# A change to a kernel

A Trainium2 kernel in raw Bass. Each change is traced through the code before it is run; then its result is given, and at the end why.

## The inputs

From the reference program:

~~~python
kernel_name = 'mk_conv_seq_d2_conv_nchw128_r4_f4dc82'
~~~

The reference program's inputs, by name, type and shape:

~~~text
x: float32 [32, 32, 16, 16]
L0_conv_ln1_w: float32 [32]
L0_conv_ln2_w: float32 [32]
L0_conv_dw_w: float32 [16, 1, 3, 3]
L0_conv_dw_b: float32 [16]
L0_conv_qkvl_w: float32 [32, 16, 1, 1]
L0_conv_qkvl_b: float32 [32]
L0_conv_fc1_w: float32 [128, 32, 1, 1]
L0_conv_fc1_b: float32 [128]
L0_conv_pos_w: float32 [128, 1, 3, 3]
L0_conv_pos_b: float32 [128]
L0_conv_fc2_w: float32 [32, 128, 1, 1]
L0_conv_fc2_b: float32 [32]
L1_conv_Wq: float32 [32, 32]
L1_conv_bq: float32 [32]
L1_conv_Wk: float32 [32, 32]
L1_conv_bk: float32 [32]
L1_conv_Wv: float32 [32, 32]
L1_conv_bv: float32 [32]
~~~

## The kernel

This version passes the check below. Parts that the changes do not touch are left out, as marked.

~~~python
from contextlib import ExitStack
import concourse.bass as bass
from concourse import mybir
ALU = mybir.AluOpType
ACT = mybir.ActivationFunctionType
F32 = mybir.dt.float32
AX_X = mybir.AxisListType.X
P = 128
C = 32
G = P // C
B = 32
SIDE = 16
NPIX = SIDE * SIDE
HALVES = 2
SLOTS = B // G
CHUNKS = SLOTS // 2
BANK = 512
C2, C4 = C // 2, C // 4
HID = 128
ROW = SIDE + 1
ROWS = SIDE + 2
IMAGE = ROWS * ROW
INNER = ROW + 1
CLASSES = 4
POOLED = NPIX // 4
QK = 2 * G * C4
LN_EPS = 1e-5
PROBS = 2
TAPS = [(dy, dx) for dy in (-1, 0, 1) for dx in (-1, 0, 1)]
CENTRE = 4
TAP_ORDER = [4, 0, 1, 2, 3, 5, 6, 7, 8]
LOW = (0, 1, 2, 3)
HIGH = (4, 5, 6, 7)
ON_DVE = 1
ON_PE = (0, 2, 3)
PIXEL_ORDER = (0, 2, 1, 3)
UNIT_ROWS = 2 * SIDE + 2
UNIT_STEPS = 2 * 9
def columns(sizes):
    at, out = 0, {}
    for name, n in sizes:
        out[name] = (at, at + n)
        at += n
    return out, at
FIRST_COLS, FIRST_N = columns([("centre", C), ("mean", C), ("ln1_w", 1), ("ln2_w", 1)])
SECOND_COLS, SECOND_N = columns([
    ("qk_w", QK), ("qk_keep", 1), ("qk_one", 1), ("attn_taps", 9 * C), ("attn_b", 1),
    ("pool", CLASSES * P), ("ident", C4), ("keep", C),
])
THIRD_COLS, THIRD_N = columns([
    ("fc1_w", HID), ("fc1_b", 1), ("taps", 9 * C), ("unit_taps", 9), ("pos_b", G), ("fc2_w", C), ("fc2_rot", G * C),
    ("fc2_b", 1), ("wq", C), ("wk", C), ("wv", P), ("bq", 1), ("bk", 1), ("bv", P),
])
def quadrant(q):
    return slice(C * q, C * (q + 1))
def rotated(g, t):
    return (g + t) % G
def build(nc, x_in, first_in, second_in, third_in, out):
    with ExitStack() as ctx:
        def sb(name, shape):
            return ctx.enter_context(nc.sbuf_tensor(name, shape, F32))
        def sem(name):
            return ctx.enter_context(nc.semaphore(name))
        ps = ctx.enter_context(nc.psum_tensor("ps", [P, 8, BANK], F32))
# ... lines 65 to 87 left out
        X = sb("X", [P, CHUNKS, BANK])
        v_tok = sb("v_tok", [P, SLOTS, 2 * P])
        prob = sb("prob", [P, PROBS * G, 2 * NPIX])
        smax = sb("smax", [P, SLOTS, 2 * G])
        row_sum = sb("row_sum", [P, SLOTS, 2 * G])
        row_inv = sb("row_inv", [P, SLOTS, 2 * G])
        def c1(name):
            return first[:, FIRST_COLS[name][0]:FIRST_COLS[name][1]]
        def c2(name):
            return second[:, SECOND_COLS[name][0]:SECOND_COLS[name][1]]
        def c3(name):
            return third[:, THIRD_COLS[name][0]:THIRD_COLS[name][1]]
        def slot(buf, s):
            return buf[:, s // 2, (s % 2) * NPIX:(s % 2 + 1) * NPIX]
        def slots(ap):
            return ap.rearrange("p (t n) -> p t n", n=NPIX)
        def in_rows(ap):
            return ap.rearrange("p (y s) -> p y s", s=SIDE)
        def padded(buf, first, n, tap):
            dy, dx = TAPS[tap]
            off = first * IMAGE + INNER + dy * ROW + dx
            return buf[:, off:off + n * IMAGE].rearrange("p (i y s) -> p i y s", i=n, s=ROW)[:, :, 0:SIDE, 0:SIDE]
        def inside(images, tap):
            dy, dx = TAPS[tap]
            return images[:, :, max(0, -dy):SIDE - max(0, dy), max(0, -dx):SIDE - max(0, dx)]
        def pixels(ap):
            return ap.rearrange("p (i y s) -> p i y s", y=SIDE, s=SIDE)
        def h_first(k, g):
            return (G * k + g) * 2
        def two(banks):
            lo, hi = banks
            return ps[:, lo:hi + 1:hi - lo, :]
        def pair(banks, k):
            return two(banks[2 * (k % 2):2 * (k % 2) + 2])[:, :, 0:NPIX]
        def acc_buf(k, g):
            return acc[:, G * (ON_PE.index(k) % 2) + g, :]
        def unit_buf(lo, hi):
            return unit[:, lo:hi, :].rearrange("p u (t n) -> p u t n", t=2)[:, :, :, 0:NPIX]
        def turn_of(k):
            return PIXEL_ORDER.index(k)
        def slot_turn(s):
            return 2 * turn_of(s // 2) + s % 2
        x_loaded = [sem(f"x_loaded{k}") for k in range(CHUNKS)]
# ... lines 131 to 142 left out
        attn_conv, attn_gelu, mixed, res1_ready = (
            sem("attn_conv"), sem("attn_gelu"), sem("mixed"), sem("res1_ready"))
        fc1_done, hid_gelu, conv_done, conv_gelu, unit_step, unit_gelu, fc2_done, X_ready = (
            sem("fc1_done"), sem("hid_gelu"), sem("conv_done"), sem("conv_gelu"), sem("unit_step"), sem("unit_gelu"), sem("fc2_done"), sem("X_ready"))
        q_proj, k_proj, q_ready, k_ready, v_proj, v_ready = (
            sem("q_proj"), sem("k_proj"), sem("q_ready"), sem("k_ready"), sem("v_proj"), sem("v_ready"))
        scores_done, max_ready, exp_done, v_scaled, av_done, y_ready, stored = (
            sem("scores_done"), sem("max_ready"), sem("exp_done"), sem("v_scaled"), sem("av_done"),
            sem("y_ready"), sem("stored"))
        dve_chain = sem("dve_chain")
        block = ctx.enter_context(nc.Block())
        @block.sync
        def _(sp):
            def load(k):
                sp.dma_start(x[:, k, :], x_in[:, k * BANK:(k + 1) * BANK]).then_inc(x_loaded[k], 16)
            load(0)
            load(1)
            sp.dma_start(second[:, :], second_in).then_inc(second_loaded, 16)
            load(2)
            load(3)
            sp.dma_start(third[:, :], third_in).then_inc(third_loaded, 16)
            for k in PIXEL_ORDER[:-1]:
                sp.wait_ge(y_ready, 2 * turn_of(k) + 2)
                sp.dma_start(out[:, k * BANK:(k + 1) * BANK], m[:, k, :]).then_inc(stored, 16)
            for s in range(SLOTS - 2, SLOTS):
                sp.wait_ge(y_ready, s + 1)
                sp.dma_start(out[:, s * NPIX:(s + 1) * NPIX], slot(m, s)).then_inc(stored, 16)
            sp.wait_ge(stored, 16 * (CHUNKS + 1))
        @block.gpsimd
        def _(pool):
            pool.memset(eps_col[:, :], LN_EPS).then_inc(eps_set, 1)
            images = hpad[:, h_first(ON_DVE, 0) * IMAGE:(h_first(ON_DVE, G) + 1) * IMAGE]
            rows = images[:, 0:2 * G * IMAGE].rearrange("p (i y s) -> p i y s", i=2 * G, s=ROW)
            below = images[:, IMAGE - ROW:IMAGE - ROW + 2 * G * IMAGE].rearrange("p (i c) -> p i c", i=2 * G)
            pool.memset(images[:, 0:ROW], 0.0).then_inc(unit_border_zeroed, 1)
            pool.memset(below[:, :, 0:2 * ROW], 0.0).then_inc(unit_border_zeroed, 1)
            pool.memset(rows[:, :, 1:SIDE + 1, 0:1], 0.0).then_inc(unit_border_zeroed, 1)
            pool.memset(kf[:, :, :], 0.0).then_inc(kf_zeroed, 1)
            pool.memset(att_blocks[:, :, :], 0.0).then_inc(blocks_zeroed, 1)
            pool.wait_ge(second_loaded, 16)
            pool.tensor_copy(mix_w[:, :, :], c2("keep").unsqueeze(1).to_broadcast([P, SLOTS, C])
                             ).then_inc(mix_preset, 1)
        @block.tensor
        def _(pe):
            def centre(ln, k, banks):
                for t in range(2):
                    s = 2 * k + t
                    for g in range(G):
                        last = pe.matmul(ps[quadrant(rotated(g, s)), banks[s % 4], 0:NPIX], c1("centre")[quadrant(g), :],
                                         slot((x, res1)[ln], s)[quadrant(g), :], start=True, stop=True)
                last.then_inc(centred[ln], 1)
            def variance(ln, k, banks):
                pe.wait_ge(squared[ln], k + 1)
                for t in range(2):
                    s = 2 * k + t
                    for g in range(G):
                        q = rotated(g, s)
                        last = pe.matmul(ps[quadrant(g), banks[s % 4], 0:NPIX], c1("mean")[quadrant(q), :],
                                         slot(swapped, s)[quadrant(q), :], start=True, stop=True)
                last.then_inc(var_ready[ln], 1)
            def qk(H, bank):
                for a in range(2):
                    k = 2 * H + a
                    pe.wait_ge(parity_split, CLASSES * (k + 1))
                    for cl in range(CLASSES):
                        at = (a * CLASSES + cl) * QK
                        last = pe.matmul(ps[:, bank, at:at + QK], parity[:, k, cl * P:(cl + 1) * P],
                                         c2("qk_w"), start=True, stop=True)
                last.then_inc(qk_proj, 1)
            def attn_conv_taps(H, lo, hi, banks):
                for i in range(lo, hi):
                    tap = TAP_ORDER[i]
                    for t in range(G):
                        s = G * H + t
                        for g in range(G):
                            last = pe.matmul(inside(pixels(ps[quadrant(rotated(g, s)), banks[t], 0:NPIX]), tap),
                                             c2("attn_taps")[quadrant(g), tap * C:(tap + 1) * C],
                                             inside(padded(npad[quadrant(g), :], s, 1, tap), tap),
                                             start=i == 0, stop=i == 8)
                if hi == 9:
                    last.then_inc(attn_conv, 1)
            def pool_queries(H, bank):
                pe.wait_ge(qk_gelu, H + 1)
                q_cols = qk_tok[:, H, :].rearrange("p (a k w d) -> p a k w d", a=2, k=CLASSES, w=2)
                for cl in range(CLASSES):
                    last = pe.matmul(ps[:, bank, 0:QK], c2("pool")[:, cl * P:(cl + 1) * P],
                                     q_cols[:, :, cl, 0, :], start=cl == 0, stop=cl == CLASSES - 1)
                last.then_inc(q_pooled, 1)
            def channel_scores(H, banks):
                pe.wait_ge(k_pooled, H + 1)
                pe.wait_ge(q_scaled, H + 1)
                for half in range(2):
                    rows = slice(POOLED * half, POOLED * (half + 1))
                    for a in range(2):
                        for g in range(G):
                            q = rotated(g, 2 * a + half)
                            last = pe.matmul(ps[quadrant(q), banks[half], a * C4:(a + 1) * C4],
                                             kf[rows, 2 * H + a, quadrant(g)],
                                             qf[rows, 2 * H + a, g * C4:(g + 1) * C4], start=True, stop=True)
                last.then_inc(att_scores, 1)
            def turn(H, bank):
                pe.wait_ge(att_placed, H + 1)
                for t in range(G):
                    for q in range(G):
                        last = pe.matmul(ps[quadrant(q), bank, t * C4:(t + 1) * C4],
                                         att_blocks[quadrant(q), H, t * C:(t + 1) * C],
                                         c2("ident")[quadrant(q), :], start=True, stop=True)
                last.then_inc(att_turned, 1)
            def mix(H, banks):
                pe.wait_ge(mix_ready, H + 1)
                pe.wait_ge(attn_gelu, 2 * H + 2)
                for t in range(G):
                    s = G * H + t
                    for g in range(G):
                        q = rotated(g, s)
                        last = pe.matmul(ps[quadrant(g), banks[t], 0:NPIX], mix_w[quadrant(q), s, :],
                                         slot(swapped, s)[quadrant(q), :],
                                         start=True, stop=True)
                last.then_inc(mixed, 1)
            def fc1(k, g, bank):
                pe.matmul(ps[:, bank, :], c3("fc1_w")[quadrant(g), :], m[quadrant(g), k, :],
                          start=True, stop=True).then_inc(fc1_done, 1)
            def fc1_all(k, banks):
                pe.wait_ge(normed[1], k + 1)
                for g in range(G):
                    fc1(k, g, banks[g])
            def conv_taps(k, lo, hi, banks):
                for i in range(lo, hi):
                    tap = TAP_ORDER[i]
                    for g in range(G):
                        for r in range(G):
                            last = pe.matmul(inside(pixels(ps[quadrant(rotated(r, g)), banks[g], :]), tap),
                                             c3("taps")[quadrant(r), tap * C:(tap + 1) * C],
                                             inside(padded(hpad[quadrant(r), :], h_first(k, g), 2, tap), tap),
                                             start=i == 0, stop=i == 8)
                if hi == 9:
                    last.then_inc(conv_done, 1)
            def fc2_hidden(k, bank):
                for g in range(G):
                    pe.matmul(ps[quadrant(g), bank, :], c3("fc2_w"), padded(hpad, h_first(k, g), 2, CENTRE),
                              start=True, stop=False)
            def fc2_hidden_slots(k, banks):
                for t in range(2):
                    for g in range(G):
                        pe.matmul(ps[quadrant(g), banks[t], 0:NPIX], c3("fc2_w"),
                                  padded(hpad, h_first(k, g) + t, 1, CENTRE), start=True, stop=False)
            def fc2_conv_slots(k, banks):
                for g in range(G):
                    pe.wait_ge(conv_gelu, G * ON_PE.index(k) + g + 1)
                    for t in range(2):
                        ins = pe.matmul(ps[quadrant(g), banks[t], 0:NPIX], c3("fc2_rot")[:, g * C:(g + 1) * C],
                                        acc_buf(k, g)[:, t * NPIX:(t + 1) * NPIX], start=False, stop=True)
                        if g == G - 1:
                            ins.then_inc(fc2_done, 1)
            def fc2_conv(k, bank):
                for g in range(G):
                    pe.wait_ge(conv_gelu, G * ON_PE.index(k) + g + 1)
                    last = pe.matmul(ps[quadrant(g), bank, :], c3("fc2_rot")[:, g * C:(g + 1) * C], acc_buf(k, g),
                                     start=False, stop=True)
                last.then_inc(fc2_done, 1)
            def fc2_units(k, bank):
                for g in range(G):
                    pe.wait_ge(unit_gelu, g // 2 + 1)
                    last = pe.matmul(ps[quadrant(g), bank, :], c3("fc2_w"), unit_buf(g, g + 1)[:, 0, :, :],
                                     start=False, stop=True)
                last.then_inc(fc2_done, 1)
            def project(w, s, bank):
                for g in range(G):
                    last = pe.matmul(ps[quadrant(rotated(g, s)), bank, 0:NPIX],
                                     c3(w)[quadrant(g), :], slot(X, s)[quadrant(g), :],
                                     start=True, stop=True)
                return last
            def queries(k, banks):
                pe.wait_ge(X_ready, turn_of(k) + 1)
                project("wq", 2 * k, banks[0])
                project("wq", 2 * k + 1, banks[1]).then_inc(q_proj, 1)
            def key_slot(s, bank):
                project("wk", s, bank).then_inc(k_proj, 1)
            def values(k, bank):
                pe.wait_ge(X_ready, turn_of(k) + 1)
                for t in range(2):
                    for jt in range(2):
                        at = (2 * t + jt) * P
                        last = pe.matmul(ps[:, bank, at:at + P], X[:, k, at:at + P], c3("wv"), start=True, stop=True)
                last.then_inc(v_proj, 1)
            def scores(s, quadrants, banks):
                for jt in range(2):
                    for q in quadrants:
                        last = pe.matmul(ps[:, banks[q], jt * NPIX:(jt + 1) * NPIX],
                                         slot(swapped, s)[quadrant(q), jt * P:(jt + 1) * P],
                                         slot(rstd, s)[quadrant(q), :], start=True, stop=True)
                last.then_inc(scores_done, 1)
            def weighted_values(s, bank):
                pe.wait_ge(v_scaled, slot_turn(s) + 1)
                for jt in range(2):
                    if s == SLOTS - 1 and jt == 1:
                        pe.wait_ge(v_scaled, slot_turn(s) + 2)
                    for g in range(G):
                        at = jt * P + g * C
                        last = pe.matmul(ps[quadrant(g), bank, 0:NPIX], v_tok[:, s, at:at + C],
                                         prob[:, G * (s % PROBS) + g, jt * NPIX:(jt + 1) * NPIX],
                                         start=jt == 0, stop=jt == 1)
                last.then_inc(av_done, 1)
            pe.wait_ge(first_loaded, 16)
            pe.wait_ge(x_loaded[0], 16)
            centre(0, 0, LOW)
            pe.wait_ge(x_loaded[1], 16)
            centre(0, 1, LOW)
            variance(0, 0, LOW)
            variance(0, 1, LOW)
            pe.wait_ge(x_loaded[2], 16)
            centre(0, 2, HIGH)
            pe.wait_ge(x_loaded[3], 16)
            centre(0, 3, HIGH)
            variance(0, 2, HIGH)
            variance(0, 3, HIGH)
            pe.wait_ge(second_loaded, 16)
            pe.wait_ge(normed[0], 4)
            attn_conv_taps(0, 0, 1, LOW)
            pe.wait_ge(log_ready[0], 3)
            qk(0, 4)
            attn_conv_taps(0, 1, 4, LOW)
            pool_queries(0, 5)
            attn_conv_taps(0, 4, 6, LOW)
            pe.wait_ge(kf_zeroed, 1)
            pe.wait_ge(log_ready[0], 4)
            channel_scores(0, (6, 7))
            attn_conv_taps(0, 6, 9, LOW)
            qk(1, 4)
            turn(0, 5)
            pe.wait_ge(attn_gelu, 2)
            mix(0, LOW)
            pool_queries(1, 6)
            pe.wait_ge(res1_ready, 1)
            centre(1, 0, LOW)
# ... lines 378 to 401 left out
            pe.wait_ge(hid_gelu, 4)
            conv_taps(0, 0, 1, LOW)
            pe.wait_ge(attn_gelu, 4)
            mix(1, HIGH)
            conv_taps(0, 1, 3, LOW)
            pe.wait_ge(res1_ready, 3)
            centre(1, 2, HIGH)
            conv_taps(0, 3, 4, LOW)
            pe.wait_ge(res1_ready, 4)
            centre(1, 3, HIGH)
            conv_taps(0, 4, 5, LOW)
            variance(1, 2, HIGH)
            variance(1, 3, HIGH)
            conv_taps(0, 5, 8, LOW)
            pe.wait_ge(log_ready[1], 4)
            fc1_all(2, HIGH)
            conv_taps(0, 8, 9, LOW)
            pe.wait_ge(hid_gelu, 6)
            conv_taps(2, 0, 1, HIGH)
            pe.wait_ge(conv_gelu, 1)
            fc2_hidden(0, 0)
            conv_taps(2, 1, 2, HIGH)
            fc2_conv(0, 0)
            conv_taps(2, 2, 3, HIGH)
            values(0, 1)
            queries(0, (2, 3))
            key_slot(0, 0)
            conv_taps(2, 3, 4, HIGH)
            pe.wait_ge(v_ready, 1)
            key_slot(1, 1)
            pe.wait_ge(q_ready, 1)
            pe.wait_ge(k_ready, 2)
            scores(0, range(G), LOW)
            conv_taps(2, 4, 7, HIGH)
            pe.wait_ge(exp_done, 2)
            scores(1, (0, 1), LOW)
            conv_taps(2, 7, 8, HIGH)
            pe.wait_ge(exp_done, 4)
            scores(1, (2, 3), LOW)
            conv_taps(2, 8, 9, HIGH)
            pe.wait_ge(exp_done, 5)
            weighted_values(0, 0)
            pe.wait_ge(normed[1], 4)
            pe.wait_ge(exp_done, 8)
            fc1(3, 0, 2)
            fc1(3, 1, 3)
            weighted_values(1, 1)
            pe.wait_ge(y_ready, 1)
            fc1(3, 2, 0)
            pe.wait_ge(y_ready, 2)
            fc1(3, 3, 1)
            pe.wait_ge(conv_gelu, 5)
            fc2_hidden(2, 4)
            fc2_conv(2, 4)
            pe.wait_ge(hid_gelu, 8)
            conv_taps(3, 0, 1, LOW)
            values(2, 5)
            queries(2, (6, 7))
            key_slot(4, 4)
            conv_taps(3, 1, 2, LOW)
            pe.wait_ge(v_ready, 2)
            key_slot(5, 5)
            pe.wait_ge(q_ready, 2)
            pe.wait_ge(k_ready, 4)
            scores(4, range(G), HIGH)
            conv_taps(3, 2, 5, LOW)
            pe.wait_ge(exp_done, 10)
            scores(5, (0, 1), HIGH)
            conv_taps(3, 5, 6, LOW)
            pe.wait_ge(exp_done, 12)
            scores(5, (2, 3), HIGH)
            conv_taps(3, 6, 9, LOW)
            pe.wait_ge(exp_done, 13)
            fc2_hidden(1, 4)
            fc2_units(1, 4)
            pe.wait_ge(exp_done, 14)
            weighted_values(4, 5)
            pe.wait_ge(exp_done, 16)
            pe.wait_ge(y_ready, 3)
            weighted_values(5, 5)
            values(1, 4)
            queries(1, (6, 7))
            pe.wait_ge(y_ready, 4)
            key_slot(2, 5)
            pe.wait_ge(v_ready, 3)
            key_slot(3, 4)
            pe.wait_ge(conv_gelu, 10)
            fc2_hidden_slots(3, (0, 1))
            fc2_conv_slots(3, (0, 1))
            pe.wait_ge(q_ready, 3)
            pe.wait_ge(k_ready, 6)
            scores(2, range(G), HIGH)
            pe.wait_ge(X_ready, 4)
            project("wq", 6, 2).then_inc(q_proj, 1)
            key_slot(6, 3)
            pe.wait_ge(exp_done, 18)
            scores(3, (0, 1), HIGH)
            pe.wait_ge(X_ready, 5)
            project("wq", 7, 0).then_inc(q_proj, 1)
            key_slot(7, 1)
            pe.wait_ge(exp_done, 20)
            scores(3, (2, 3), HIGH)
            pe.wait_ge(q_ready, 4)
            values(3, 2)
            pe.wait_ge(exp_done, 21)
            weighted_values(2, 4)
            pe.wait_ge(q_ready, 5)
            pe.wait_ge(k_ready, 8)
            pe.wait_ge(v_ready, 4)
            scores(6, range(G), LOW)
            pe.wait_ge(exp_done, 24)
            scores(7, (1, 2, 3), HIGH)
            pe.wait_ge(y_ready, 5)
            weighted_values(3, 4)
            pe.wait_ge(y_ready, 6)
            scores(7, (0,), HIGH)
            pe.wait_ge(exp_done, 7 * G)
            weighted_values(6, 0)
            pe.wait_ge(exp_done, 8 * G - 2)
            weighted_values(7, 1)
        @block.scalar
        def _(act):
            def square(ln, k, banks):
                act.wait_ge(centred[ln], k + 1)
                act.activation(slots(swapped[:, k, :]), pair(banks, k), ACT.Square
                               ).then_inc(squared[ln], 1)
            def inverse_root(ln, k, banks):
                act.wait_ge(var_ready[ln], k + 1)
                act.activation(slots(rstd[:, k, :]), pair(banks, k), ACT.Ln, bias=eps_col[:, :]
                               ).then_inc(log_ready[ln], 1)
                act.wait_ge(log_ready[ln], k + 1)
                act.activation(rstd[:, k, :], rstd[:, k, :], ACT.Exp, scale=-0.5).then_inc(rstd_ready[ln], 1)
            def qk_act(H, bank):
                act.wait_ge(qk_proj, H + 1)
                act.activation(qk_tok[:, H, :], ps[:, bank, :], ACT.Gelu).then_inc(qk_gelu, 1)
            def scale_queries(H, bank):
                act.wait_ge(q_pooled, H + 1)
                act.activation(qf[:, 2 * H:2 * H + 2, :], ps[:, bank, 0:QK].rearrange("p (a d) -> p a d", a=2),
                               ACT.Copy, scale=1.0 / 9.0).then_inc(q_scaled, 1)
            def channel_exp(H):
                act.wait_ge(att_shifted, H + 1)
                act.activation(att[:, H, :], att[:, H, :], ACT.Exp).then_inc(att_exp, 1)
            def attn_act(k, banks):
                act.wait_ge(attn_conv, k // 2 + 1)
                act.activation(slots(swapped[:, k, :]), pair(banks, k), ACT.Gelu,
                               bias=c2("attn_b")).then_inc(attn_gelu, 1)
            def hidden(k, g, banks):
                act.wait_ge(fc1_done, G * k + g + 2)
                act.activation(padded(hpad, h_first(k, g), 4, CENTRE),
                               two(banks).rearrange("p g (t y s) -> p (g t) y s", t=2, s=SIDE),
                               ACT.Gelu, bias=c3("fc1_b")).then_inc(hid_gelu, 1)
            def conv_act(k, banks):
                act.wait_ge(conv_done, ON_PE.index(k) + 1)
                if ON_PE.index(k) >= 2:
                    act.wait_ge(fc2_done, ON_PE.index(k) - 1)
                for g in range(G):
                    act.activation(acc_buf(k, g), ps[:, banks[g], :], ACT.Gelu, bias=c3("pos_b")[:, g:g + 1]
                                   ).then_inc(conv_gelu, 1)
            def unit_act(g):
                act.wait_ge(unit_step, UNIT_STEPS * (g // 2 + 1))
                both = unit_buf(g, g + 2)
                act.activation(both, both, ACT.Gelu).then_inc(unit_gelu, 1)
            def key_slot(s, bank):
                act.wait_ge(k_proj, slot_turn(s) + 1)
                act.activation(slot(swapped, s), ps[:, bank, 0:NPIX], ACT.Identity, bias=c3("bk")).then_inc(k_ready, 1)
            def pixel_exp_by_tokens(s, banks):
                act.wait_ge(av_done, slot_turn(s) - PROBS + 1)
                for jt in range(2):
                    for n, q in enumerate((1, 2, 3, 0)):
                        g = (q - s) % G
                        act.wait_ge(max_ready, G * slot_turn(s) + n + 1)
                        last = act.activation(prob[:, G * (s % PROBS) + g, jt * NPIX:(jt + 1) * NPIX],
                                              ps[:, banks[q], jt * NPIX:(jt + 1) * NPIX], ACT.Exp,
                                              bias=smax[:, s, 2 * q + jt:2 * q + jt + 1],
                                              accum_out=row_sum[:, s, jt * G + g:jt * G + g + 1])
                    last.then_inc(exp_done, 2)
            def pixel_exp(s, banks):
                if slot_turn(s) >= PROBS:
                    act.wait_ge(av_done, slot_turn(s) - PROBS + 1)
                for q in range(G):
                    g = (q - s) % G
                    act.wait_ge(max_ready, G * slot_turn(s) + q + 1)
                    for jt in range(2):
                        last = act.activation(prob[:, G * (s % PROBS) + g, jt * NPIX:(jt + 1) * NPIX],
                                              ps[:, banks[q], jt * NPIX:(jt + 1) * NPIX], ACT.Exp,
                                              bias=smax[:, s, 2 * q + jt:2 * q + jt + 1],
                                              accum_out=row_sum[:, s, jt * G + g:jt * G + g + 1])
                    last.then_inc(exp_done, 1)
            exp_tables, gelu_tables = "natural_log_exp_and_others", "gelu_and_others"
            act.dma_start(first[:, :], first_in).then_inc(first_loaded, 16)
            act.preload_act_table_set(exp_tables)
            act.wait_ge(eps_set, 1)
            square(0, 0, LOW)
            square(0, 1, LOW)
            inverse_root(0, 0, LOW)
            inverse_root(0, 1, LOW)
            square(0, 2, HIGH)
            square(0, 3, HIGH)
            inverse_root(0, 2, HIGH)
            inverse_root(0, 3, HIGH)
            act.preload_act_table_set(gelu_tables)
            qk_act(0, 4)
            act.preload_act_table_set(exp_tables)
            scale_queries(0, 5)
            channel_exp(0)
            act.preload_act_table_set(gelu_tables)
            act.wait_ge(second_loaded, 16)
            attn_act(0, LOW)
            attn_act(1, LOW)
            qk_act(1, 4)
            act.preload_act_table_set(exp_tables)
            scale_queries(1, 6)
            square(1, 0, LOW)
            square(1, 1, LOW)
            channel_exp(1)
            inverse_root(1, 0, LOW)
            inverse_root(1, 1, LOW)
            act.preload_act_table_set(gelu_tables)
            act.wait_ge(third_loaded, 16)
            hidden(0, 0, (0, 1))
            hidden(0, 2, (2, 3))
            hidden(1, 0, (0, 1))
            hidden(1, 2, (2, 3))
            attn_act(2, HIGH)
            attn_act(3, HIGH)
            act.preload_act_table_set(exp_tables)
            square(1, 2, HIGH)
            square(1, 3, HIGH)
            inverse_root(1, 2, HIGH)
            inverse_root(1, 3, HIGH)
            act.preload_act_table_set(gelu_tables)
            hidden(2, 0, (4, 5))
            hidden(2, 2, (6, 7))
            conv_act(0, LOW)
            act.preload_act_table_set(exp_tables)
            key_slot(0, 0)
            key_slot(1, 1)
            pixel_exp(0, LOW)
            pixel_exp(1, LOW)
            act.preload_act_table_set(gelu_tables)
            conv_act(2, HIGH)
            hidden(3, 0, (2, 3))
            hidden(3, 2, (0, 1))
            unit_act(0)
            unit_act(2)
            act.preload_act_table_set(exp_tables)
            key_slot(4, 4)
            key_slot(5, 5)
            pixel_exp(4, HIGH)
            pixel_exp(5, HIGH)
            act.preload_act_table_set(gelu_tables)
            conv_act(3, LOW)
            act.preload_act_table_set(exp_tables)
            key_slot(2, 5)
            key_slot(3, 4)
            pixel_exp(2, HIGH)
            key_slot(6, 3)
            key_slot(7, 1)
            pixel_exp(3, HIGH)
            pixel_exp(6, LOW)
            pixel_exp_by_tokens(7, HIGH)
        @block.vector
        def _(dve):
            count = [0]
            def link(ins):
                count[0] += 1
                ins.then_inc(dve_chain, 1)
                dve.wait_ge(dve_chain, count[0])
            def normalise_input(k):
                dve.wait_ge(rstd_ready[0], k + 1)
                for s in (2 * k, 2 * k + 1):
                    dve.scalar_tensor_tensor(out=padded(npad, s, 1, CENTRE)[:, 0, :, :], in0=in_rows(slot(x, s)),
                                             scalar=c1("ln1_w"), in1=in_rows(slot(rstd, s)),
                                             op0=ALU.mult, op1=ALU.mult).then_inc(normed[0], 1)
            def split_parities(k):
                dve.wait_ge(normed[0], 2 * (k + 1))
                for cl in range(CLASSES):
                    dve.tensor_scalar(parity[:, k, cl * P:(cl + 1) * P].rearrange("p (t i j) -> p t i j", t=2, j=SIDE // 2),
                                      padded(npad, 2 * k, 2, CENTRE)[:, :, cl // 2::2, cl % 2::2],
                                      c2("qk_keep"), c2("qk_one"), ALU.mult, ALU.add).then_inc(parity_split, 1)
            def pool_keys(H):
                dve.wait_ge(qk_gelu, H + 1)
                k_cols = qk_tok[:, H, :].rearrange("p (a k w g d) -> p a w g d k", a=2, k=CLASSES, w=2, g=G)
                for a in range(2):
                    ins = dve.tensor_reduce(
                        kf[:, 2 * H + a, :].rearrange("p (g c) -> p g c", g=G)[:, :, 0:C4],
                        k_cols[:, a, 1, :, :, :], AX_X, ALU.max)
                ins.then_inc(k_pooled, 1)
            def softmax_in(H, banks):
                dve.wait_ge(att_scores, H + 1)
                lo, hi = banks
                raw = ps[:, lo:hi + 1:hi - lo, 0:2 * C4].rearrange("p h (a d) -> p a h d", a=2)
                peak = att_max[:, H, :].rearrange("p (a h) -> p a h", a=2)
                link(dve.tensor_reduce(peak, raw, AX_X, ALU.max))
                dve.tensor_tensor(att[:, H, :].rearrange("p (a h d) -> p a h d", a=2, h=2), raw,
                                  peak.unsqueeze(3).to_broadcast([P, 2, 2, C4]), ALU.subtract
                                  ).then_inc(att_shifted, 1)
            def softmax_out(H):
                dve.wait_ge(att_exp, H + 1)
                e = att[:, H, :].rearrange("p (t d) -> p t d", t=G)
                link(dve.tensor_reduce(att_sum[:, H, :], e, AX_X, ALU.add))
                link(dve.reciprocal(att_inv[:, H, :], att_sum[:, H, :]))
                dve.tensor_tensor(att_blocks[:, H, :].rearrange("p (t c) -> p t c", t=G)[:, :, 0:C4], e,
                                  att_inv[:, H, :].unsqueeze(2).to_broadcast([P, G, C4]), ALU.mult
                                  ).then_inc(att_placed, 1)
            def mix_weights(H, bank):
                dve.wait_ge(att_turned, H + 1)
                dve.tensor_copy(mix_w[:, G * H:G * (H + 1), C - C4:C], ps[:, bank, 0:G * C4].rearrange("p (t d) -> p t d", t=G)
                                ).then_inc(mix_ready, 1)
            def residual(k, banks):
                dve.wait_ge(mixed, k // 2 + 1)
                dve.tensor_tensor(slots(res1[:, k, :]), pair(banks, k), slots(x[:, k, :]), ALU.add
                                  ).then_inc(res1_ready, 1)
            def normalise(k):
                dve.wait_ge(rstd_ready[1], k + 1)
                dve.scalar_tensor_tensor(out=m[:, k, :], in0=res1[:, k, :], scalar=c1("ln2_w"),
                                         in1=rstd[:, k, :], op0=ALU.mult, op1=ALU.mult).then_inc(normed[1], 1)
            def conv_steps(lo, hi):
                for n in range(lo, hi):
                    both, within = divmod(n, UNIT_STEPS)
                    i, g = within // 2, 2 * both + within % 2
                    if within == 0:
                        dve.wait_ge(hid_gelu, G // 2 * ON_DVE + both + 1)
                    tap = TAP_ORDER[i]
                    dy, dx = TAPS[tap]
                    weight = c3("unit_taps")[:, tap:tap + 1]
                    at = h_first(ON_DVE, g) * IMAGE + INNER + dy * ROW + dx
                    source = hpad[:, at:at + UNIT_ROWS * ROW].rearrange("p (y s) -> p y s", s=ROW)[:, :, 0:SIDE]
                    sums = unit[:, g, 0:UNIT_ROWS * SIDE].rearrange("p (y s) -> p y s", s=SIDE)
                    if i == 0:
                        dve.tensor_scalar(sums, source, weight, c3("pos_b")[:, 0:1], ALU.mult, ALU.add
                                          ).then_inc(unit_step, 1)
                    else:
                        dve.wait_ge(unit_step, n - 1)
                        dve.scalar_tensor_tensor(out=sums, in0=source, scalar=weight, in1=sums,
                                                 op0=ALU.mult, op1=ALU.add).then_inc(unit_step, 1)
            def finish_block(k, bank):
                dve.wait_ge(fc2_done, turn_of(k) + 1)
                dve.scalar_tensor_tensor(out=X[:, k, :], in0=ps[:, bank, :], scalar=c3("fc2_b"), in1=res1[:, k, :],
                                         op0=ALU.add, op1=ALU.add).then_inc(X_ready, 1)
            def queries(k, banks):
                dve.wait_ge(q_proj, turn_of(k) + 1)
                dve.tensor_scalar(slots(rstd[:, k, :]), two(banks)[:, :, 0:NPIX], c3("bq"), None, ALU.add
                                  ).then_inc(q_ready, 1)
            def finish_block_slot(s, bank):
                dve.wait_ge(fc2_done, s - 2)
                dve.scalar_tensor_tensor(out=slot(X, s), in0=ps[:, bank, 0:NPIX], scalar=c3("fc2_b"), in1=slot(res1, s),
                                         op0=ALU.add, op1=ALU.add).then_inc(X_ready, 1)
            def query_slot(s, bank):
                dve.wait_ge(q_proj, s - 2)
                dve.tensor_scalar(slot(rstd, s), ps[:, bank, 0:NPIX], c3("bq"), None, ALU.add).then_inc(q_ready, 1)
            def scale_values_by_tokens(s, jt):
                dve.wait_ge(exp_done, G * slot_turn(s) + 2 * (jt + 1))
                link(dve.reciprocal(row_inv[:, s, jt * G:(jt + 1) * G], row_sum[:, s, jt * G:(jt + 1) * G]))
                v = v_tok[:, s, jt * P:(jt + 1) * P].rearrange("p (n c) -> p n c", c=C)
                dve.tensor_tensor(v, v, row_inv[:, s, jt * G:(jt + 1) * G].unsqueeze(2).to_broadcast([P, G, C]), ALU.mult
                                  ).then_inc(v_scaled, 1)
            def values(k, bank):
                dve.wait_ge(v_proj, turn_of(k) + 1)
                dve.tensor_tensor(v_tok[:, 2 * k:2 * k + 2, :].rearrange("p t (j c) -> p (t j) c", j=2),
                                  ps[:, bank, :].rearrange("p (n c) -> p n c", c=P),
                                  c3("bv").unsqueeze(1).to_broadcast([P, 4, P]), ALU.add).then_inc(v_ready, 1)
            def maxima(s, quadrants, banks, scored):
                dve.wait_ge(scores_done, scored)
                for q in quadrants:
                    dve.tensor_reduce(smax[:, s, 2 * q:2 * q + 2], ps[:, banks[q], :].rearrange("p (j i) -> p j i", j=2),
                                      AX_X, ALU.max, negate=True).then_inc(max_ready, 1)
            def scale_values(s):
                dve.wait_ge(exp_done, G * (slot_turn(s) + 1))
                link(dve.reciprocal(row_inv[:, s, :], row_sum[:, s, :]))
                v = v_tok[:, s, :].rearrange("p (n c) -> p n c", c=C)
                dve.tensor_tensor(v, v, row_inv[:, s, :].unsqueeze(2).to_broadcast([P, 2 * G, C]), ALU.mult
                                  ).then_inc(v_scaled, 1)
            def finish(s, bank):
                dve.wait_ge(av_done, slot_turn(s) + 1)
                dve.tensor_tensor(slot(m, s), ps[:, bank, 0:NPIX], slot(X, s), ALU.add).then_inc(y_ready, 1)
            dve.wait_ge(first_loaded, 16)
            for k in range(CHUNKS):
# ... lines 780 to 794 left out
            softmax_in(1, (5, 7))
            softmax_out(1)
            mix_weights(1, 0)
            normalise(0)
            normalise(1)
            dve.wait_ge(third_loaded, 16)
            dve.wait_ge(unit_border_zeroed, 3)
            conv_steps(0, 6)
            residual(2, HIGH)
            residual(3, HIGH)
            conv_steps(6, 13)
            normalise(2)
            conv_steps(13, 14)
            normalise(3)
            conv_steps(14, 23)
            finish_block(0, 0)
            conv_steps(23, 24)
            values(0, 1)
            queries(0, (2, 3))
            conv_steps(24, 25)
            maxima(0, range(G), LOW, 1)
            conv_steps(25, 26)
            maxima(1, (0, 1), LOW, 2)
            scale_values(0)
            maxima(1, (2, 3), LOW, 3)
            conv_steps(26, 28)
            finish(0, 0)
            conv_steps(28, 29)
            scale_values(1)
            conv_steps(29, 30)
            finish(1, 1)
            conv_steps(30, 36)
            finish_block(2, 4)
            values(2, 5)
            queries(2, (6, 7))
            maxima(4, range(G), HIGH, 4)
            maxima(5, (0, 1), HIGH, 5)
            scale_values(4)
            maxima(5, (2, 3), HIGH, 6)
            finish_block(1, 4)
            finish(4, 5)
            scale_values(5)
            values(1, 4)
            queries(1, (6, 7))
            finish(5, 5)
            maxima(2, range(G), HIGH, 7)
            finish_block_slot(6, 0)
            finish_block_slot(7, 1)
            maxima(3, (0, 1), HIGH, 8)
            query_slot(6, 2)
            query_slot(7, 0)
            scale_values(2)
            maxima(3, (2, 3), HIGH, 9)
            values(3, 2)
            finish(2, 4)
            maxima(6, range(G), LOW, 10)
            scale_values(3)
            finish(3, 4)
            maxima(7, (1, 2, 3), HIGH, 11)
            maxima(7, (0,), HIGH, 12)
            scale_values(6)
            finish(6, 0)
            scale_values_by_tokens(7, 0)
            scale_values_by_tokens(7, 1)
            finish(7, 1)
def kernel(x, L0_conv_ln1_w, L0_conv_ln2_w, L0_conv_dw_w, L0_conv_dw_b, L0_conv_qkvl_w, L0_conv_qkvl_b,
           L0_conv_fc1_w, L0_conv_fc1_b, L0_conv_pos_w, L0_conv_pos_b, L0_conv_fc2_w, L0_conv_fc2_b,
           L1_conv_Wq, L1_conv_bq, L1_conv_Wk, L1_conv_bk, L1_conv_Wv, L1_conv_bv):
    import numpy as np
    import concourse.bacc as bacc
    from concourse.bass_utils import run_bass_kernel_spmd
    f = np.float32
    def arr(a):
        return np.asarray(a)
    def stacked(a):
        return np.tile(arr(a).reshape(C, -1), (G, 1))
    def diagonals(taps):
        n = len(taps)
        out = np.zeros((n, 9, C), f)
        out[np.arange(n), :, np.arange(n) % C] = taps
        return out
    def turned(a):
        a = arr(a).reshape(G, C, -1)
        return np.stack([np.concatenate([a[(q - g) % G] for q in range(G)]) for g in range(G)], 1)
    side2 = SIDE // 2
    pool = np.zeros((P, CLASSES, P), f)
    for cl in range(CLASSES):
        for half in range(2):
            for i in range(side2):
                for j in range(side2):
                    for a in ((i,) if cl // 2 == 0 else (i - 1, i)):
                        for b in ((j,) if cl % 2 == 0 else (j - 1, j)):
                            if a >= 0 and b >= 0:
                                pool[half * POOLED + a * side2 + b, cl, half * POOLED + i * side2 + j] = 1
    qk_keep = np.ones((P, 1), f)
    qk_keep[0] = 0
    qk_one = np.zeros((P, 1), f)
    qk_one[0] = 1
    dw = arr(L0_conv_dw_w).reshape(C2, 9)
# ... lines 894 to 914 left out
    def side_by_side(cols, n, **parts):
        out = np.zeros((P, n), f)
        for name, (a, b) in cols.items():
            out[:, a:b] = parts[name].reshape(P, b - a)
        return out
# ... lines 920 to 925 left out
    third = side_by_side(THIRD_COLS, THIRD_N, fc1_w=stacked(arr(L0_conv_fc1_w).reshape(HID, C).T),
# ... lines 927 to 930 left out
                         bv=np.broadcast_to(np.tile(arr(L1_conv_bv), G), (P, P)))
    xs = arr(x).reshape(G, SLOTS, C, NPIX).transpose(0, 2, 1, 3).reshape(P, CHUNKS * BANK)
    nc = bacc.Bacc("TRN2", target_bir_lowering=False, num_devices=1)
    arrays = {"x_in": np.ascontiguousarray(xs), "first_in": first, "second_in": second, "third_in": third}
    args = [nc.dram_tensor(n, a.shape, F32, kind="ExternalInput").ap() for n, a in arrays.items()]
    args.append(nc.dram_tensor("y", (P, CHUNKS * BANK), F32, kind="ExternalOutput").ap())
    build(nc, *args)
    r = run_bass_kernel_spmd(nc, [arrays], core_ids=[0])
    y = np.asarray(r.results[0]["y"]).reshape(G, C, SLOTS, NPIX)
    return y.transpose(0, 2, 1, 3).reshape(B, C, SIDE, SIDE)
~~~

## The check

Each version is built for the chip and then run in the instruction-level simulator with its race detector on. The run must end, and the outputs must be finite and agree with the reference within bounds. A version can fail by a data race, a semaphore race, a deadlock, NaN or inf, wrong values, a read of memory that it has not written, or a refusal by the build. The simulator fills memory that was never written with NaN and refuses most reads of bytes that still belong to an earlier tile. The race detector takes semaphore waits and drains, with what follows from them, as order. Queue order serves between TensorE's matmuls and transposes, except in the row-tile case below; on another engine it does not order a compute instruction's write after an earlier compute instruction's read, whatever the distance. It also counts as data races, when nothing orders them, two engines on one PSUM bank and 32-partition quadrant, reads included; two matmuls from different row tiles of one tiling mode into one bank and quadrant; and two Pool instructions in which different Q7 cores both read or both write the same 16 partitions, the cores being counted from each operand's start partition. A wait on an engine's compute instruction covers its earlier compute instructions. Most reads of SBUF or PSUM bytes last written under another tensor's name are refused, padding included.

## Change 1, to the kernel above

~~~diff
--- before.py
+++ after.py
@@ -25,7 +25,7 @@
 POOLED = NPIX // 4
 QK = 2 * G * C4
 LN_EPS = 1e-5
-PROBS = 2
+PROBS = 4
 TAPS = [(dy, dx) for dy in (-1, 0, 1) for dx in (-1, 0, 1)]
 CENTRE = 4
 TAP_ORDER = [4, 0, 1, 2, 3, 5, 6, 7, 8]
@@ -340,7 +340,7 @@
                     for g in range(G):
                         at = jt * P + g * C
                         last = pe.matmul(ps[quadrant(g), bank, 0:NPIX], v_tok[:, s, at:at + C],
-                                         prob[:, G * (s % PROBS) + g, jt * NPIX:(jt + 1) * NPIX],
+                                         prob[:, G * (slot_turn(s) % PROBS) + g, jt * NPIX:(jt + 1) * NPIX],
                                          start=jt == 0, stop=jt == 1)
                 last.then_inc(av_done, 1)
             pe.wait_ge(first_loaded, 16)
@@ -453,72 +453,74 @@
             pe.wait_ge(conv_gelu, 5)
             fc2_hidden(2, 4)
             fc2_conv(2, 4)
+            fc2_hidden(1, 6)
             pe.wait_ge(hid_gelu, 8)
             conv_taps(3, 0, 1, LOW)
             values(2, 5)
-            queries(2, (6, 7))
+            fc2_units(1, 6)
             key_slot(4, 4)
             conv_taps(3, 1, 2, LOW)
+            pe.wait_ge(X_ready, 3)
+            queries(2, (6, 7))
             pe.wait_ge(v_ready, 2)
             key_slot(5, 5)
             pe.wait_ge(q_ready, 2)
             pe.wait_ge(k_ready, 4)
             scores(4, range(G), HIGH)
-            conv_taps(3, 2, 5, LOW)
+            conv_taps(3, 2, 4, LOW)
             pe.wait_ge(exp_done, 10)
             scores(5, (0, 1), HIGH)
-            conv_taps(3, 5, 6, LOW)
+            conv_taps(3, 4, 5, LOW)
             pe.wait_ge(exp_done, 12)
             scores(5, (2, 3), HIGH)
-            conv_taps(3, 6, 9, LOW)
+            conv_taps(3, 5, 7, LOW)
             pe.wait_ge(exp_done, 13)
-            fc2_hidden(1, 4)
-            fc2_units(1, 4)
+            values(1, 4)
             pe.wait_ge(exp_done, 14)
-            weighted_values(4, 5)
+            key_slot(2, 5)
             pe.wait_ge(exp_done, 16)
-            pe.wait_ge(y_ready, 3)
-            weighted_values(5, 5)
-            values(1, 4)
             queries(1, (6, 7))
-            pe.wait_ge(y_ready, 4)
-            key_slot(2, 5)
             pe.wait_ge(v_ready, 3)
             key_slot(3, 4)
+            conv_taps(3, 7, 8, LOW)
+            pe.wait_ge(q_ready, 3)
+            pe.wait_ge(k_ready, 6)
+            scores(2, range(G), HIGH)
+            conv_taps(3, 8, 9, LOW)
+            pe.wait_ge(exp_done, 17)
+            weighted_values(4, 4)
+            pe.wait_ge(exp_done, 18)
+            weighted_values(5, 5)
+            pe.wait_ge(exp_done, 20)
+            scores(3, (2, 3), HIGH)
+            pe.wait_ge(y_ready, 4)
+            scores(3, (0, 1), HIGH)
             pe.wait_ge(conv_gelu, 10)
             fc2_hidden_slots(3, (0, 1))
             fc2_conv_slots(3, (0, 1))
-            pe.wait_ge(q_ready, 3)
-            pe.wait_ge(k_ready, 6)
-            scores(2, range(G), HIGH)
             pe.wait_ge(X_ready, 4)
             project("wq", 6, 2).then_inc(q_proj, 1)
             key_slot(6, 3)
-            pe.wait_ge(exp_done, 18)
-            scores(3, (0, 1), HIGH)
             pe.wait_ge(X_ready, 5)
             project("wq", 7, 0).then_inc(q_proj, 1)
             key_slot(7, 1)
-            pe.wait_ge(exp_done, 20)
-            scores(3, (2, 3), HIGH)
             pe.wait_ge(q_ready, 4)
             values(3, 2)
             pe.wait_ge(exp_done, 21)
-            weighted_values(2, 4)
+            weighted_values(2, 6)
             pe.wait_ge(q_ready, 5)
             pe.wait_ge(k_ready, 8)
             pe.wait_ge(v_ready, 4)
             scores(6, range(G), LOW)
             pe.wait_ge(exp_done, 24)
-            scores(7, (1, 2, 3), HIGH)
             pe.wait_ge(y_ready, 5)
-            weighted_values(3, 4)
-            pe.wait_ge(y_ready, 6)
-            scores(7, (0,), HIGH)
+            scores(7, range(G), HIGH)
+            pe.wait_ge(exp_done, 25)
+            weighted_values(3, 0)
             pe.wait_ge(exp_done, 7 * G)
-            weighted_values(6, 0)
+            weighted_values(6, 1)
             pe.wait_ge(exp_done, 8 * G - 2)
-            weighted_values(7, 1)
+            weighted_values(7, 2)
         @block.scalar
         def _(act):
             def square(ln, k, banks):
@@ -567,22 +569,22 @@
             def pixel_exp_by_tokens(s, banks):
                 act.wait_ge(av_done, slot_turn(s) - PROBS + 1)
                 for jt in range(2):
-                    for n, q in enumerate((1, 2, 3, 0)):
+                    for q in range(G):
                         g = (q - s) % G
-                        act.wait_ge(max_ready, G * slot_turn(s) + n + 1)
-                        last = act.activation(prob[:, G * (s % PROBS) + g, jt * NPIX:(jt + 1) * NPIX],
+                        act.wait_ge(max_ready, G * slot_turn(s) + q + 1)
+                        last = act.activation(prob[:, G * (slot_turn(s) % PROBS) + g, jt * NPIX:(jt + 1) * NPIX],
                                               ps[:, banks[q], jt * NPIX:(jt + 1) * NPIX], ACT.Exp,
                                               bias=smax[:, s, 2 * q + jt:2 * q + jt + 1],
                                               accum_out=row_sum[:, s, jt * G + g:jt * G + g + 1])
                     last.then_inc(exp_done, 2)
-            def pixel_exp(s, banks):
+            def pixel_exp(s, banks, quadrants=range(G)):
                 if slot_turn(s) >= PROBS:
                     act.wait_ge(av_done, slot_turn(s) - PROBS + 1)
-                for q in range(G):
+                for n, q in enumerate(quadrants):
                     g = (q - s) % G
-                    act.wait_ge(max_ready, G * slot_turn(s) + q + 1)
+                    act.wait_ge(max_ready, G * slot_turn(s) + n + 1)
                     for jt in range(2):
-                        last = act.activation(prob[:, G * (s % PROBS) + g, jt * NPIX:(jt + 1) * NPIX],
+                        last = act.activation(prob[:, G * (slot_turn(s) % PROBS) + g, jt * NPIX:(jt + 1) * NPIX],
                                               ps[:, banks[q], jt * NPIX:(jt + 1) * NPIX], ACT.Exp,
                                               bias=smax[:, s, 2 * q + jt:2 * q + jt + 1],
                                               accum_out=row_sum[:, s, jt * G + g:jt * G + g + 1])
@@ -649,15 +651,15 @@
             key_slot(5, 5)
             pixel_exp(4, HIGH)
             pixel_exp(5, HIGH)
+            key_slot(2, 5)
+            key_slot(3, 4)
+            pixel_exp(2, HIGH)
             act.preload_act_table_set(gelu_tables)
             conv_act(3, LOW)
             act.preload_act_table_set(exp_tables)
-            key_slot(2, 5)
-            key_slot(3, 4)
-            pixel_exp(2, HIGH)
+            pixel_exp(3, HIGH, (2, 3, 0, 1))
             key_slot(6, 3)
             key_slot(7, 1)
-            pixel_exp(3, HIGH)
             pixel_exp(6, LOW)
             pixel_exp_by_tokens(7, HIGH)
         @block.vector
@@ -826,37 +828,36 @@
             conv_steps(30, 36)
             finish_block(2, 4)
             values(2, 5)
+            finish_block(1, 6)
             queries(2, (6, 7))
             maxima(4, range(G), HIGH, 4)
             maxima(5, (0, 1), HIGH, 5)
             scale_values(4)
             maxima(5, (2, 3), HIGH, 6)
-            finish_block(1, 4)
-            finish(4, 5)
+            values(1, 4)
             scale_values(5)
-            values(1, 4)
             queries(1, (6, 7))
+            maxima(2, range(G), HIGH, 7)
+            finish(4, 4)
             finish(5, 5)
-            maxima(2, range(G), HIGH, 7)
+            maxima(3, (2, 3), HIGH, 8)
+            maxima(3, (0, 1), HIGH, 9)
+            scale_values(2)
             finish_block_slot(6, 0)
             finish_block_slot(7, 1)
-            maxima(3, (0, 1), HIGH, 8)
             query_slot(6, 2)
             query_slot(7, 0)
-            scale_values(2)
-            maxima(3, (2, 3), HIGH, 9)
             values(3, 2)
-            finish(2, 4)
+            finish(2, 6)
             maxima(6, range(G), LOW, 10)
             scale_values(3)
-            finish(3, 4)
-            maxima(7, (1, 2, 3), HIGH, 11)
-            maxima(7, (0,), HIGH, 12)
+            maxima(7, range(G), HIGH, 11)
+            finish(3, 0)
             scale_values(6)
-            finish(6, 0)
+            finish(6, 1)
             scale_values_by_tokens(7, 0)
             scale_values_by_tokens(7, 1)
-            finish(7, 1)
+            finish(7, 2)
 def kernel(x, L0_conv_ln1_w, L0_conv_ln2_w, L0_conv_dw_w, L0_conv_dw_b, L0_conv_qkvl_w, L0_conv_qkvl_b,
            L0_conv_fc1_w, L0_conv_fc1_b, L0_conv_pos_w, L0_conv_pos_b, L0_conv_fc2_w, L0_conv_fc2_b,
            L1_conv_Wq, L1_conv_bq, L1_conv_Wk, L1_conv_bk, L1_conv_Wv, L1_conv_bv):
~~~

### Trace

1. Hunks in order.
 - `PROBS` 2→4: `prob` grows from 8 to 16 rows of 512 fp32, and both `av_done` thresholds in ACT shift.
 - `weighted_values`: `prob` index becomes `slot_turn(s) % PROBS`.
 - PE body: block 1's fc2 moves to bank 6, `queries(2)` goes after `X_ready` 3, `conv_taps(3)` is cut differently, slots 2/3 projections and scores come earlier, and weighted values use banks 4, 5, 6, 0, 1, 2.
 - ACT helpers: natural quadrant order in `pixel_exp_by_tokens`, a `quadrants` argument in `pixel_exp`, and the new index.
 - ACT body: `key_slot(2)`, `key_slot(3)`, `pixel_exp(2)` go before `conv_act(3)`; `pixel_exp(3)` takes (2,3,0,1).
 - DVE body: the matching order, banks and `scores_done` values.

2. Space. `prob` is now 16*512*4 = 32 KiB per partition. Visible uses suggest: `hpad` about 38 KiB, `npad` 10, `x`/`res1`/`swapped`/`rstd`/`m`/`X` 48, `v_tok` 8, `acc` 16, `unit` 9, `parity` 8, `qk_tok` 4, constants 8, the rest about 5. That is about 186 KiB against the roughly 208 KiB the Trainium skill's SBUF page gives as usable. The allocations themselves are partly left out, but about 20 KiB remain.

3. `prob` reuse. `slot_turn` is s0:0, s1:1, s4:2, s5:3, s2:4, s3:5, s6:6, s7:7. The groups used are 0,1,2,3,0,1,2,3, with the same expression in ACT and PE. `weighted_values` is issued 0,1,4,5,2,3,6,7, so `av_done` 1..8 follows turn. `pixel_exp(2)` waits `av_done` 1 (slot 0 read), `pixel_exp(3)` waits 2, `pixel_exp(6)` waits 3 (slot 4), and slot 7 waits 7-4+1 = 4 (slot 5). Slots 4 and 5 skip the wait but write groups 2 and 3 for the first time. Each overwrite follows the right reader.

4. Block 1's fc2 in bank 6. `fc2_hidden(1, 6)` follows `fc2_conv(2, 4)`, whose last wait is `conv_gelu` 8, so `conv_act(2)` has read banks 4..7. The hidden images of block 1 were done at `hid_gelu` 4. Does anything clear the bits in bank 6 before `fc2_units(1, 6)` adds? Between them stand `conv_taps(3,0,1,LOW)` in banks 0..3 and `values(2,5)` in bank 5. Nothing touches bank 6, so the open sum survives. `fc2_units` waits `unit_gelu` 1 and 2; ACT reaches `unit_act` after `hidden(3,...)`, whose `fc1` matmuls are already issued, and DVE finishes `conv_steps(30, 36)` before `finish_block(2, 4)`. No cycle.

5. Counters there. `fc2_done`: block 0 gives 1, block 2 gives 2, block 1 gives 3, then slots 4 and 5. `finish_block(2,4)` waits 2, `finish_block(1,6)` waits 3. `X_ready` runs 1, 2, 3 in that order; `values(2,5)` waits 2. `key_slot(4,4)` reuses bank 4 after that same wait. `queries(2,(6,7))` now waits `X_ready` 3, covering the DVE read of bank 6; bank 7 was free at `conv_gelu` 8. DVE runs `values(2,5)`, `finish_block(1,6)`, `queries(2)`; PE supplies `v_proj` 2, `fc2_done` 3, `q_proj` 2 in that order.

6. Slots 4 and 5 scores. `scores(4)` needs `q_ready` 2 and `k_ready` 4; bank 5 was released from `values` by `v_ready` 2 before `key_slot(5,5)`. `exp_done` 10 frees banks 4 and 5, 12 frees 6 and 7. Since each exp waits for `max_ready`, the DVE maxima reads are covered too. `conv_taps(3)` runs 0-1, 1-2, 2-4, 4-5, 5-7, 7-8, 8-9: every tap once, the stop last, `conv_done` 3.

7. Early slots 2 and 3. `exp_done` 13 means slot 5's bank 4 is read, then `values(1,4)` writes it. 14 frees bank 5 for `key_slot(2,5)`; 16 frees 6 and 7 for `queries(1)`. `v_ready` 3 comes before `key_slot(3,4)`. Could DVE block? It runs `values(1,4)`, `scale_values(5)` (exp 16), `queries(1)` (`q_proj` 3); `maxima(5,(2,3))` is earlier, so ACT can reach 16. `k_proj` 5 and 6 match `slot_turn+1`. `scores(2)` waits `q_ready` 3 and `k_ready` 6, releasing all four banks.

8. Output banks 4 and 5. ACT's `pixel_exp(2)` gives 17..20. At 17 bank 4 is free for `weighted_values(4,4)` (`v_scaled` 3); at 18 bank 5 for `weighted_values(5,5)` (`v_scaled` 4). The removed `y_ready` 3 wait guarded a shared bank 5; the banks now differ. `scores(3,(2,3))` takes 6,7 after 20. `scores(3,(0,1))` takes 4,5 after `y_ready` 4, meaning both `finish` reads ended. DVE runs `maxima(2)`, `finish(4,4)`, `finish(5,5)`, then maxima at `scores_done` 8 and 9. PE needs nothing later than the finishes before 9.

9. Does the (2,3,0,1) order pair with its maxima? `max_ready` 21, 22 come from q 2, 3 and 23, 24 from q 0, 1. `pixel_exp(3)` waits 20+n+1 with the same sequence. Each exp therefore sees its own maximum. Its first increment, 21, means bank 6 is read, which is what `weighted_values(2, 6)` needs; `v_scaled` 5 is from `scale_values(2)`.

10. Block 3. `conv_act(3)` follows `pixel_exp(2)` in ACT and needs only `conv_done` 3 and `fc2_done` 1 (acc rows 0..3 last read by `fc2_conv(0)`). The surrounding table preloads select Gelu and then exp. `conv_gelu` 10 frees banks 0,1; `fc2_conv_slots` waits through 12, so banks 2,3 are free for `project("wq",6,2)` and `key_slot(6,3)`. `X_ready` 4 frees bank 0, 5 frees bank 0's successor use at bank 1: precisely, 4 ends the slot 6 read of bank 0 and 5 the slot 7 read of bank 1. `values(3,2)` follows `q_ready` 4, the read of bank 2.

11. Tail. `scores(6,LOW)` waits `q_ready` 5, `k_ready` 8, `v_ready` 4, clearing banks 0..3. `scores(7,HIGH)` waits `exp_done` 24 for 4,5,7 and `y_ready` 5 for bank 6 (`finish(2,6)`); DVE places that finish before `maxima(6)`. `exp_done` 25 is slot 6 q0, freeing bank 0 for `weighted_values(3,0)` with `v_scaled` 6. 28 frees bank 1, and bank 2 as well, for slots 6 and 7. DVE order `maxima(6)`, `scale_values(3)`, `maxima(7)`, `finish(3,0)`, `scale_values(6)`: PE issues `scores(7)` before `weighted_values(3,0)`, and `exp_done` 24 comes from `pixel_exp(3)`, independent of slot 7. No cycle.

12. Slot 7 by tokens. `maxima(7, range(G))` and ACT both use 0..3 at 29..32. `exp_done` is 30, then 32; `scale_values_by_tokens` waits 30 and 32; PE waits `v_scaled` 8, then 9 for jt 1. `row_sum` columns jt*4+g agree.

13. Same-engine data on DVE. The skill's VectorE page says its DRAIN does not make a read-after-write safe, so chains are needed. `scale_values(2)` reads `v_tok` from `values(1)`: `v_ready` 3 → PE `key_slot(3)` → ACT `k_ready` 6 → scores → `exp_done` 20. `scale_values(6)` has `v_ready` 4 → `scores(6)` → 28. `finish(2,6)` reads X written at `X_ready` 3, awaited by PE before `av_done` 5. Each is ordered by waits.

14. Stores wait `y_ready` 2, 4, 6, 7, 8; finishes run 0,1,4,5,2,3,6,7, so each count covers its slots. Each of these semaphores is raised by one engine in order.

15. No fault was found. The riskiest access is the matmul output of `weighted_values(4, 4)` into a scores bank while slot 2 is still in softmax; `pe.wait_ge(exp_done, 17)` with slot 2's q0 first closes it, and `y_ready` 4 closes the reuse after. The unseen allocations leave small doubt. The forecast is a pass.

Verdict before the run: it passes the check (chance of passing: 93 in 100).

### Result

The version passed the check. It also gave the right result on a Trainium2 chip.

## Why change 1 passed

A near version failed with a data race:

~~~text
PsumBankConflict: PSUM bank conflict (core 0): PE WRITE(ps) and the earlier Activation READ(ps) both use PSUM bank 6, partitions 0-31, and nothing orders them: the earlier instruction is Activation instruction #66 and engine PE is only synchronized with Activation instructions through #63.
Prior Instruction I-1572 : ACT Activation out=[dt.float32@acc_set+3072:[[4096, 128], [1, 512]]] in=[dt.float32@ps_set+3072:[[4096, 128], [1, 512]], dt.float32@third_set+428:[[913, 128], [1, 1]], 1, 0] func=ActivationFunctionType.Gelu  update:S[conv_gelu]++1
[cut]
~~~

From that version to this one (the hunks that bear on the fault; 6 others are left out):

~~~diff
--- before.py
+++ after.py
@@ -451,8 +451,8 @@
             pe.wait_ge(y_ready, 2)
             fc1(3, 3, 1)
-            fc2_hidden(1, 6)
             pe.wait_ge(conv_gelu, 5)
             fc2_hidden(2, 4)
             fc2_conv(2, 4)
+            fc2_hidden(1, 6)
             pe.wait_ge(hid_gelu, 8)
             conv_taps(3, 0, 1, LOW)
~~~

The passing order could most easily have broken where block 1's fc2 moved into bank 6. `conv_act(2, HIGH)` on ACT reads that bank through `ps[:, banks[g], :]` at g=2, raising `conv_gelu` to 7.

The near version issued `fc2_hidden(1, 6)` before `pe.wait_ge(conv_gelu, 5)`. No PE wait then covered that read. The message names a PE write of bank 6 after Activation #66, with PE synchronized only through #63. #66 writes at `acc_set+3072`, which is row 6 of `acc`: block 2, g=2.

Here `fc2_hidden(1, 6)` follows `fc2_conv(2, 4)`, whose `pe.wait_ge(conv_gelu, G * ON_PE.index(k) + g + 1)` runs 5 to 8. The value 8 covers every Gelu of block 2. The plain `conv_gelu` 5 wait would not have been enough by itself.

The deciding rule is the check's and the message's: nothing ordered the two engines on one bank and quadrant. The PSUM page says a real overlap raises `PSUM_COLLISION` on trn2. That the near version collides on a chip was not run; this version gave the right result on a chip.

In the kernel before the change, `fc2_hidden(1, 4)` stood far later, after `pe.wait_ge(exp_done, 13)` and after `fc2_conv(2, 4)`.

The trace in hindsight. The forecast was right. Step 4 decided it: it tied the move into bank 6 to the last wait in `fc2_conv(2, 4)`, `conv_gelu` 8, and checked that nothing clears the open sum before `fc2_units(1, 6)`. That is exactly where the near version failed.

One phrase is false. Step 5 says "then slots 4 and 5"; `fc2_done` reaches the counts 4 and 5, but the slots are 6 and 7, as `dve.wait_ge(fc2_done, s - 2)` shows. The other counts recompute correctly.

Step 15 ranked `weighted_values(4, 4)` as the riskiest access; the near run points to `fc2_hidden(1, 6)` instead. Step 2 rested partly on left-out allocations, and the successful build settles that the space fits.

To carry over. When a matmul group moves to another PSUM bank, find the last reader of that bank on every engine and check that the waits PE has already passed, with what follows from them, cover that reader, not just the first increment of its group.
